# A change to a kernel

A Trainium2 kernel in Tile for eight cores. Each change is traced through the code before it is run; then its result is given, and at the end why.

## The inputs

From the reference program:

~~~python
kernel_name = 'mk_seq_preln_d1_jaxref_r8_2951e1'
_drawn_inputs = setup_float32
def setup_float32(seed: int=0):
    np.random.seed(seed)
    _w = jnp.asarray
    def _L0_attn_setup():
        import jax, jax.numpy as jnp
        import numpy as np
        DIM = 128
        HEADS = 16
        DIM_HEAD = 64
        SCALE = 16.0
        EPS = 1e-05
        def layernorm(x, g):
            mean = jnp.mean(x, axis=-1, keepdims=True)
            var = jnp.var(x, axis=-1, keepdims=True)
            return (x - mean) * jax.lax.rsqrt(var + EPS) * g
        def l2norm(t):
            return t / jnp.maximum(jnp.linalg.norm(t, axis=-1, keepdims=True), 1e-12)
        key = jax.random.key(0)
        ks = jax.random.split(key, 5)
        inner = HEADS * DIM_HEAD
        x = jax.random.normal(ks[0], (2, 256, DIM), dtype=jnp.float32)
        Wq = jax.random.normal(ks[1], (inner, DIM), dtype=jnp.float32) * 0.02
        Wkv = jax.random.normal(ks[2], (2 * DIM_HEAD, DIM), dtype=jnp.float32) * 0.02
        Wout = jax.random.normal(ks[3], (DIM, inner), dtype=jnp.float32) * 0.02
        g1 = jnp.ones((DIM,), dtype=jnp.float32)
        g2 = jnp.ones((DIM,), dtype=jnp.float32)
        return {'x': x, 'g1': g1, 'Wq': Wq, 'Wkv': Wkv, 'Wout': Wout, 'g2': g2}
    _L0_attn_in = _L0_attn_setup()
    def _L0_ffn_setup():
        import jax, jax.numpy as jnp
        import numpy as np
        import math
        N_EXP = 8
        TOP_K = 2
        CAPACITY_FACTOR = 1.25
        def _capacity(num_tokens):
            cap = math.floor(TOP_K * CAPACITY_FACTOR * num_tokens / N_EXP)
            cap += cap % 2
            return int(cap)
        key = jax.random.key(0)
        k1, k2, k3, k4 = jax.random.split(key, 4)
        B, C, d = (4, 128, 128)
        x = jax.random.normal(k1, (B, C, d), dtype=jnp.float32)
        w_g = jax.random.normal(k2, (d, N_EXP), dtype=jnp.float32) * 0.02
        c_fc = jax.random.normal(k3, (N_EXP, d, 4 * d), dtype=jnp.float32) * 0.02
        c_proj = jax.random.normal(k4, (N_EXP, 4 * d, d), dtype=jnp.float32) * 0.02
        return {'x': x, 'w_g': w_g, 'c_fc': c_fc, 'c_proj': c_proj}
    _L0_ffn_in = _L0_ffn_setup()
    _d = {'L0_attn_x': _L0_attn_in['x'], 'L0_attn_g1': _L0_attn_in['g1'], 'L0_attn_Wq': _L0_attn_in['Wq'], 'L0_attn_Wkv': _L0_attn_in['Wkv'], 'L0_attn_Wout': _L0_attn_in['Wout'], 'L0_attn_g2': _L0_attn_in['g2'], 'L0_ffn_w_g': _L0_ffn_in['w_g'], 'L0_ffn_c_fc': _L0_ffn_in['c_fc'], 'L0_ffn_c_proj': _L0_ffn_in['c_proj']}
    _x0 = _d['L0_attn_x']
    _d['L0_attn_x'] = jax.random.normal(jax.random.fold_in(jax.random.key(0), 1), (8, 512, 128), dtype=_x0.dtype)
    del _x0
    return _d
def setup_float32(seed=0):
    import zlib
    import numpy as np
    out = dict(_drawn_inputs(seed))
    spreads = {'L0_attn_g1': (1.0, 0.2), 'L0_attn_g2': (1.0, 0.2)}
    factors = {}
    for name, (base, spread) in spreads.items():
        noise = np.random.default_rng([zlib.crc32(name.encode()), seed]).standard_normal(out[name].shape)
        drawn = base * np.exp(spread * noise) if base else spread * noise
        out[name] = jnp.asarray(drawn.astype(out[name].dtype))
    for name, factor in factors.items():
        out[name] = (out[name] * factor).astype(out[name].dtype)
    return out
def setup_inputs():
    return {k: jnp.asarray(v).astype(jnp.bfloat16) for k, v in setup_float32(0).items()}
~~~

## The kernel

This version passes the check below.

~~~python
import numpy as np
import ml_dtypes
from concourse import mybir
import concourse.bass as bass
BF = mybir.dt.bfloat16
F32 = mybir.dt.float32
I32 = mybir.dt.int32
U32 = mybir.dt.uint32
AF = mybir.ActivationFunctionType
OP = mybir.AluOpType
AX = mybir.AxisListType
EPS = 1e-5
CAP = 1280.0
G8 = [list(range(8))]
S32 = float(2.0 ** 32)
LN2 = float(np.log(2.0))
ORDER = (3, 2, 1, 0)
def input_shard_spec():
    return {"L0_attn_x": (("core_a", "core_b", "hbm"), None, None)}
def _sel():
    sel = np.zeros((32, 8, 128))
    for h in range(16):
        for k in (h, 16 + h):
            sel[k, h // 2, (h % 2) * 64:(h % 2) * 64 + 64] = 1
    return sel.reshape(32, 1024).astype(ml_dtypes.bfloat16)
def _ctab():
    p = np.arange(128)
    ident = np.eye(128)
    tri = (p[None, :] >= p[:, None]).astype(np.float32)
    ones = np.ones((128, 128))
    bd = (p[:, None] // 64 == p[None, :] // 64).astype(np.float32)
    bo = (p[:, None] // 64 == np.arange(2)[None, :]).astype(np.float32)
    return np.concatenate([ident, tri, ones, bd, bo], 1).astype(ml_dtypes.bfloat16)
def kernel(tc, ins, outs):
    nc = tc.nc
    x = ins["L0_attn_x"]
    out = outs[0]
    ctab = nc.inline_tensor(_ctab(), name="ctab")
    seltab = nc.inline_tensor(_sel(), name="seltab")
    c = np.arange(8)
    lt = np.repeat((c[None, :] < c[:, None]).astype(np.float32)[:, :, None], 128, 2)
    lttab = nc.inline_tensor(lt, name="lttab")
    pid = nc.sync.partition_id()
    with (
        tc.sbuf_pool(name="cst", bufs=1) as cst,
        tc.sbuf_pool(name="wrk", bufs=2) as wrk,
        tc.psum_pool(name="pss", bufs=2) as pss,
        tc.psum_pool(name="psv", bufs=1) as psv,
        tc.psum_pool(name="psm", bufs=2) as psm,
        tc.manual_schedule(),
    ):
        call = cst.tile([8, 16], F32, name="call")
        every = [cst.tile([128, 8, 128], BF, name=f"every{b}") for b in range(4)]
        _body(tc, nc, ins, x, out, ctab, seltab, lttab, pid, cst, wrk, pss, psv, psm, call, every)
def _body(tc, nc, ins, x, out, ctab, seltab, lttab, pid, cst, wrk, pss, psv, psm, call, every):
    V, S, P, T, Y = nc.vector, nc.scalar, nc.gpsimd, nc.tensor, nc.sync
    def bank(shape, dt, name):
        return psm.tile(shape, dt, name=name, tag="m")
    xs = cst.tile([128, 4, 128], BF, name="xs")
    xv = x[0].rearrange("(b p) d -> p b d", p=128)
    Y.dma_start(out=xs[:, 3, :], in_=xv[:, 3, :])
    wq = cst.tile([128, 8, 128], BF, name="wq")
    S.dma_start(out=wq[:], in_=ins["L0_attn_Wq"][:, :].rearrange("(p i) d -> p i d", i=8))
    Y.dma_start(out=xs[:, 0:3, :], in_=xv[:, 0:3, :])
    C = cst.tile([128, 514], BF, name="C")
    S.dma_start(out=C[:], in_=ctab[:, :])
    wkv = cst.tile([128, 128], BF, name="wkv")
    Y.dma_start(out=wkv[:], in_=ins["L0_attn_Wkv"][:, :])
    g1 = cst.tile([128, 1], BF, name="g1")
    S.dma_start(out=g1[:], in_=ins["L0_attn_g1"][:].unsqueeze(1))
    S.preload_act_table_set("natural_log_exp_and_others")
    sel_t = cst.tile([32, 8, 128], BF, name="sel")
    Y.dma_start(out=sel_t[:].rearrange("p a b -> p (a b)"), in_=seltab[:, :])
    wo = cst.tile([128, 1024], BF, name="wo")
    Y.dma_start(out=wo[:], in_=ins["L0_attn_Wout"][:, :])
    g2 = cst.tile([128, 128], BF, name="g2")
    Y.dma_start(out=g2[:], in_=ins["L0_attn_g2"][:].partition_broadcast(128))
    wg = cst.tile([128, 8], BF, name="wg")
    Y.dma_start(out=wg[:], in_=ins["L0_ffn_w_g"][:, :])
    L0 = cst.tile([8, 128], F32, name="L0")
    Y.dma_start(out=L0[:], in_=lttab[bass.ds(pid, 1)].rearrange("a c m -> (a c) m"))
    fc = cst.tile([128, 8, 512], BF, name="fc")
    Y.dma_start(out=fc[:], in_=ins["L0_ffn_c_fc"][:, :, :].rearrange("e d f -> d e f"))
    pj = cst.tile([128, 8, 4, 128], BF, name="pj")
    Y.dma_start(out=pj[:], in_=ins["L0_ffn_c_proj"][:, :, :].rearrange("e (p c) d -> p e c d", c=4))
    ident = C[:, 0:128]
    tri = C[:, 128:256]
    ones = C[:, 256:384]
    bd = C[:, 384:512]
    bo = C[:, 512:514]
    ones8 = cst.tile([8, 128], F32, name="ones8")
    V.memset(ones8[:], 1.0)
    bq = cst.tile([128, 3], F32, name="bq")
    V.memset(bq[:, 0:1], 16.0 * LN2)
    V.memset(bq[:, 1:2], 20.0 * LN2)
    V.memset(bq[:, 2:3], float(2.0 ** -63))
    va = cst.tile([128, 4, 65], BF, name="va")
    V.memset(va[:, :, 64:65], 1.0)
    io8 = cst.tile([128, 8], F32, name="io8")
    P.iota(io8[:], pattern=[[1, 8]], base=0, channel_multiplier=0, allow_small_or_imprecise_dtypes=True)
    st = cst.tile([128, 4, 6], F32, name="st")
    mv = cst.tile([128, 4, 2], F32, name="mv")
    rs = cst.tile([128, 4], F32, name="rs")
    xn = cst.tile([128, 4, 128], BF, name="xn")
    xnT = cst.tile([128, 4, 128], BF, name="xnT")
    wqT = cst.tile([128, 8, 128], BF, name="wqT")
    kvT = cst.tile([128, 128], BF, name="kvT")
    woT = cst.tile([128, 8, 128], BF, name="woT")
    def lnstat(b0, b1):
        for b in range(b0, b1):
            V.bn_stats(st[:, b, :], xs[:, b, :])
        for b in range(b0, b1):
            V.bn_aggr(mv[:, b, :], st[:, b, :])
        r = rs[:, b0:b1]
        V.tensor_scalar(r, mv[:, b0:b1, 1], 1.0 + EPS, EPS * EPS, OP.mult, OP.add)
        S.activation(r, r, AF.Ln)
        S.activation(r, r, AF.Exp, scale=-0.5)
    def center(b):
        V.tensor_scalar(xn[:, b, :], xs[:, b, :], mv[:, b, 0:1], rs[:, b:b + 1], OP.subtract, OP.mult)
    lnstat(3, 4)
    g1f = cst.tile([128, 1], F32, name="g1f")
    V.tensor_copy(g1f[:], g1[:])
    t = bank([128, 8, 128], BF, "wqt")
    for i in range(8):
        T.transpose(t[:, i, :], wq[:, i, :], ident)
    tk = bank([128, 128], BF, "wkt")
    T.transpose(tk[:], wkv[:], ident)
    V.tensor_scalar(wqT[:].rearrange("d u (r i e) -> d (u r) i e", r=2, i=8),
                    t[:].rearrange("d i (h e) -> d h i e", h=16), g1f[:], None, OP.mult)
    center(3)
    t = bank([128, 128], BF, "xt3")
    T.transpose(t[:], xn[:, 3, :], ident)
    V.tensor_copy(xnT[:, 3, :], t[:])
    V.tensor_scalar(kvT[:, 0:64].rearrange("d (i e) -> d i e", i=8),
                    tk[:, 0:64].rearrange("d (e i) -> d i e", i=8), g1f[:], None, OP.mult)
    V.tensor_scalar(kvT[:, 64:128], tk[:, 64:128], g1f[:], None, OP.mult)
    qn = [cst.tile([128, 8, 128], BF, name=f"qn{i}") for i in range(4)]
    qps = pss.tile([128, 2, 512], F32, name="q3", tag="s")
    sbs = pss.tile([128, 2, 512], F32, name="b3", tag="s")
    sq3 = wrk.tile([128, 2, 512], BF, name="sq3")
    r3 = cst.tile([128, 2, 512], F32, name="r3")
    for g in range(2):
        for u in range(4):
            T.matmul(qps[:, g, u * 128:(u + 1) * 128], lhsT=wqT[:, 4 * g + u, :], rhs=xnT[:, 3, :], start=True, stop=True)
    for g in range(2):
        S.activation(sq3[:, g, :], qps[:, g, :], AF.Square)
        T.matmul(sbs[:, g, :], lhsT=bd, rhs=sq3[:, g, :], start=True, stop=True)
    lnstat(0, 3)
    for b in range(3):
        center(b)
    t = bank([128, 3, 128], BF, "xt")
    for b in range(3):
        T.transpose(t[:, b, :], xn[:, b, :], ident)
    V.tensor_copy(xnT[:, 0:3, :], t[:])
    kp = bank([128, 4, 128], F32, "kp")
    for b in range(4):
        T.matmul(kp[:, b, :], lhsT=xnT[:, b, :], rhs=kvT[:], start=True, stop=True)
    ks = cst.tile([128, 4, 64], F32, name="ks")
    kr = cst.tile([128, 4, 1], F32, name="kr")
    for g in range(2):
        S.activation(r3[:, g, :], sbs[:, g, :], AF.Ln, scale=256.0 * S32, bias=bq[:, 2:3])
        S.activation(r3[:, g, :], r3[:, g, :], AF.Exp, scale=-0.5, bias=bq[:, 1:2])
        if g == 0:
            S.activation(ks[:], kp[:, :, 0:64], AF.Square)
            V.tensor_reduce(kr[:, :, 0], ks[:], AX.X, OP.add)
            V.tensor_scalar(kr[:, :, 0], kr[:, :, 0], 1e-24, None, OP.max)
            S.activation(kr[:, :, 0], kr[:, :, 0], AF.Ln, scale=S32)
            S.activation(kr[:, :, 0], kr[:, :, 0], AF.Exp, scale=-0.5, bias=bq[:, 0:1])
    kn = cst.tile([128, 4, 2, 64], BF, name="kn")
    V.scalar_tensor_tensor(qn[3][:, 0:4, :].rearrange("p a t -> p (a t)"), r3[:, 0, :], 16e12, qps[:, 0, :], OP.min, OP.mult)
    V.tensor_tensor(kn[:], kp[:, :, 0:64].unsqueeze(2).to_broadcast([128, 4, 2, 64]),
                    kr[:].unsqueeze(2).to_broadcast([128, 4, 2, 64]), OP.mult)
    tkn = bank([128, 4, 128], BF, "tkn")
    kT = cst.tile([128, 4, 128], BF, name="kT")
    for b in (3, 2, 1, 0):
        T.transpose(tkn[:, b, :], kn[:, b].rearrange("p a d -> p (a d)"), ident)
    V.tensor_copy(kT[:], tkn[:])
    V.scalar_tensor_tensor(qn[3][:, 4:8, :].rearrange("p a t -> p (a t)"), r3[:, 1, :], 16e12, qps[:, 1, :], OP.min, OP.mult)
    V.tensor_copy(va[:, :, 0:64], kp[:, :, 64:128])
    x1 = cst.tile([128, 4, 128], F32, name="x1")
    x2T = cst.tile([128, 4, 128], BF, name="x2T")
    m8 = cst.tile([128, 4, 8], F32, name="m8")
    mk = cst.tile([128, 4, 2, 8], BF, name="mk")
    pT = {}
    on = {}
    def wout_prep():
        t = bank([128, 8, 128], BF, "wot")
        for i in range(8):
            T.transpose(t[:, i, :], wo[:, i * 128:(i + 1) * 128], ident)
        V.tensor_copy(woT[:], t[:])
        yield
    def qprep(i):
        qT = wrk.tile([128, 8, 128], BF, name="qT")
        sq = wrk.tile([128, 8, 128], BF, name="sq")
        for g in range(2):
            qp = bank([128, 4, 128], F32, "qp")
            for u in range(4):
                T.matmul(qp[:, u, :], lhsT=wqT[:, 4 * g + u, :], rhs=xnT[:, i, :], start=True, stop=True)
            a = slice(4 * g, 4 * g + 4)
            V.tensor_copy(qT[:, a, :], qp[:])
            P.tensor_tensor(sq[:, a, :], qT[:, a, :], qT[:, a, :], OP.mult)
            yield
        yield
        ss = bank([128, 16], F32, "ss")
        for u in range(8):
            T.matmul(ss[:, 2 * u:2 * u + 2], lhsT=sq[:, u, :], rhs=bo, start=True, stop=True)
        rq = wrk.tile([128, 16], F32, name="rq")
        V.tensor_scalar(rq[:], ss[:], 256.0, 1e-24, OP.mult, OP.max)
        S.activation(rq[:], rq[:], AF.Ln, scale=S32)
        S.activation(rq[:], rq[:], AF.Exp, scale=-0.5, bias=bq[:, 1:2])
        rr = wrk.tile([128, 32], BF, name="rr")
        yield
        V.tensor_copy(rr[:, 0:16], rq[:])
        V.tensor_tensor(rr[:, 16:32], rq[:], rr[:, 0:16], OP.subtract)
        yield
        t = bank([32, 128], BF, "rrt")
        T.transpose(t[:], rr[:], ident)
        rT = wrk.tile([32, 128], BF, name="rT")
        V.tensor_copy(rT[:], t[:])
        yield
        for g in range(2):
            rb = bank([128, 4, 128], F32, "rb")
            for u in range(4):
                T.matmul(rb[:, u, :], lhsT=sel_t[:, 4 * g + u, :], rhs=rT[:], start=True, stop=True)
            V.tensor_tensor(qn[i][:, 4 * g:4 * g + 4, :], qT[:, 4 * g:4 * g + 4, :], rb[:], OP.mult)
            yield
    def pvgroup(i, g):
        pv = psv.tile([128, 2, 512], F32, name="pv", tag="v")
        js = list(range(i - 1, -1, -1)) + [i]
        for hh in range(8):
            u, par = hh // 2, hh % 2
            o = pv[:, hh // 4, (hh % 4) * 65:(hh % 4) * 65 + 65]
            for n, j in enumerate(js):
                T.matmul(o, lhsT=pT[i, g, j][:, par, u, :], rhs=va[:, j, :], start=(n == 0), stop=(n == i))
            if hh % 4 == 3 and hh < 7:
                yield
        pvv = pv[:, :, 0:260].rearrange("p a (h c) -> p a h c", c=65)
        rz = wrk.tile([128, 2, 4, 1], F32, name="rz")
        V.reciprocal(rz[:], pvv[:, :, :, 64:65])
        V.tensor_tensor(on[i][:, 8 * g:8 * g + 8, :].rearrange("p (a h) d -> p a h d", a=2),
                        pvv[:, :, :, 0:64], rz[:].to_broadcast([128, 2, 4, 64]), OP.mult)
        yield
    def rstd(name, var, newton):
        v = wrk.tile([128, 1], F32, name=name)
        V.tensor_scalar(v[:], var, EPS, None, OP.add)
        r = wrk.tile([128, 1], F32, name=name + "r")
        if not newton:
            S.activation(r[:], v[:], AF.Ln)
            S.activation(r[:], r[:], AF.Exp, scale=-0.5)
            return r
        V.tensor_scalar(r[:].bitcast(I32), v[:].bitcast(I32), 1, None, OP.logical_shift_right)
        V.tensor_scalar(r[:].bitcast(I32), r[:].bitcast(I32), -1.0, float(0x5f3759df), OP.mult, OP.add)
        a = wrk.tile([128, 1], F32, name=name + "a")
        for _ in range(3):
            V.scalar_tensor_tensor(a[:], r[:], r[:], v[:], OP.mult, OP.mult)
            V.tensor_scalar(a[:], a[:], -0.5, 1.5, OP.mult, OP.add)
            V.tensor_tensor(r[:], r[:], a[:], OP.mult)
        return r
    def tail(i, newton):
        t = bank([128, 8, 128], BF, "ont")
        onf = on[i][:].rearrange("p h d -> p (h d)")
        for u in range(8):
            T.transpose(t[:, u, :], onf[:, u * 128:(u + 1) * 128], ident)
        oT = wrk.tile([128, 8, 128], BF, name="oT")
        V.tensor_copy(oT[:], t[:])
        yield
        ao = bank([128, 128], F32, "ao")
        for u in range(8):
            T.matmul(ao[:], lhsT=oT[:, u, :], rhs=woT[:, u, :], start=(u == 0), stop=(u == 7))
        s6 = wrk.tile([128, 6], F32, name="s6")
        m2 = wrk.tile([128, 2], F32, name="m2")
        V.bn_stats(s6[:], ao[:])
        V.bn_aggr(m2[:], s6[:])
        tt = wrk.tile([128, 128], F32, name="tt")
        V.scalar_tensor_tensor(tt[:], ao[:], m2[:, 0:1], g2[:], OP.subtract, OP.mult)
        r = rstd("va1", m2[:, 1:2], newton)
        yield
        V.scalar_tensor_tensor(x1[:, i, :], tt[:], r[:, 0:1], xs[:, i, :], OP.mult, OP.add)
        s6 = wrk.tile([128, 6], F32, name="s6")
        m2 = wrk.tile([128, 2], F32, name="m2")
        V.bn_stats(s6[:], x1[:, i, :])
        V.bn_aggr(m2[:], s6[:])
        r = rstd("va2", m2[:, 1:2], newton)
        yield
        x2 = wrk.tile([128, 128], BF, name="x2")
        V.tensor_scalar(x2[:], x1[:, i, :], m2[:, 0:1], r[:, 0:1], OP.subtract, OP.mult)
        yield
        t = bank([128, 128], BF, "x2t")
        T.transpose(t[:], x2[:], ident)
        V.tensor_copy(x2T[:, i, :], t[:])
        yield
        t = bank([128, 8], F32, "lgp")
        T.matmul(t[:], lhsT=x2T[:, i, :], rhs=wg[:], start=True, stop=True)
        lg = wrk.tile([128, 8], F32, name="lg")
        V.tensor_copy(lg[:], t[:])
        ix = wrk.tile([128, 8], U32, name="ix")
        V.max_with_indices(m8[:, i, :], ix[:], lg[:])
        ixf = wrk.tile([128, 2, 1], F32, name="ixf")
        V.tensor_copy(ixf[:, :, 0], ix[:, 0:2])
        V.tensor_tensor(mk[:, i], io8[:].unsqueeze(1).to_broadcast([128, 2, 8]),
                        ixf[:].to_broadcast([128, 2, 8]), OP.is_equal)
        yield
    wt = cst.tile([128, 4, 8], F32, name="wt")
    def routing():
        rk = bank([128, 5, 16], F32, "rk")
        for b in (4, 0, 1, 2, 3):
            last = min(b, 3)
            for bb in range(last + 1):
                T.matmul(rk[:, b, :], lhsT=tri if bb == b else ones,
                         rhs=mk[:, bb].rearrange("p k e -> p (k e)"), start=(bb == 0), stop=(bb == last))
        cnt = cst.tile([1, 16], F32, name="cnt")
        V.tensor_copy(cnt[:], rk[0:1, 4, :])
        rks = cst.tile([128, 4, 16], F32, name="rks")
        V.tensor_copy(rks[:], rk[:, 0:4, :])
        with tc.collective(replica_groups=G8, shared_outs=[call[:]], sems=1) as cc:
            (recv,) = cc.sems
            inc = cc.remote_dma_broadcast_einops(call[:], cnt[:], remote_sem=recv, repeat="R p f -> S (R p) f")
            cc.wait_inc(recv, inc, acquire=[call[:]])
        pr2 = cst.tile([128, 4, 2], F32, name="pr2")
        dv = wrk.tile([128, 4], F32, name="dv")
        V.tensor_tensor(dv[:], m8[:, :, 0], m8[:, :, 1], OP.subtract)
        S.activation(dv[:], dv[:], AF.Tanh, scale=0.5)
        V.tensor_scalar(pr2[:, :, 0], dv[:], 0.5, 0.5, OP.mult, OP.add)
        V.tensor_scalar(pr2[:, :, 1], dv[:], -0.5, 0.5, OP.mult, OP.add)
        yield
        yield
        bs = bank([128, 16], F32, "bs")
        T.matmul(bs[:], lhsT=L0[:], rhs=call[:], start=True, stop=False)
        T.matmul(bs[:, 8:16], lhsT=ones8[:], rhs=call[:, 0:8], start=False, stop=True)
        thr = wrk.tile([128, 1, 16], F32, name="thr")
        V.tensor_scalar(thr[:, 0, :], bs[:], -1.0, CAP, OP.mult, OP.add)
        kpm = wrk.tile([128, 4, 16], F32, name="kpm")
        V.tensor_tensor(kpm[:], rks[:], thr[:].to_broadcast([128, 4, 16]), OP.is_le)
        V.tensor_tensor(kpm[:], kpm[:], mk[:].rearrange("p b k e -> p b (k e)"), OP.mult)
        w1 = wrk.tile([128, 4, 2, 8], F32, name="w1")
        V.tensor_tensor(w1[:], kpm[:].rearrange("p b (k e) -> p b k e", k=2),
                        pr2[:].unsqueeze(3).to_broadcast([128, 4, 2, 8]), OP.mult)
        V.tensor_tensor(wt[:], w1[:, :, 0, :], w1[:, :, 1, :], OP.add)
        yield
    units = []
    for i in ORDER:
        on[i] = cst.tile([128, 16, 64], BF, name=f"on{i}")
        for g in range(2):
            for j in [i] + list(range(i - 1, -1, -1)):
                units.append((i, g, j))
    tasks = []
    def step(n=1):
        for _ in range(n):
            for task in list(tasks):
                try:
                    next(task)
                except StopIteration:
                    tasks.remove(task)
    def scores(un):
        i, g, j = un
        s = pss.tile([128, 2, 512], F32, name="s", tag="s")
        for par in range(2):
            lo = 64 * par
            T.matmul(s[:, par, :], lhsT=kT[lo:lo + 64, j, :],
                     rhs=qn[i][lo:lo + 64, 4 * g:4 * g + 4, :].rearrange("p a t -> p (a t)"), start=True, stop=True)
        return s
    def chain(*gens):
        for gg in gens:
            yield from gg
    sp = scores(units[0])
    qtask = {2: qprep(2)}
    tasks.append(qtask[2])
    step(2)
    tasks.append(wout_prep())
    for n, (i, g, j) in enumerate(units):
        s = sp
        if n + 1 < len(units):
            qt = qtask.pop(units[n + 1][0], None) if units[n + 1][0] != i else None
            if qt is not None:
                for _ in qt:
                    pass
            sp = scores(units[n + 1])
        pt = cst.tile([128, 2, 4, 128], BF, name=f"pT{i}{g}{j}")
        pT[i, g, j] = pt
        S.activation(pt[:].rearrange("p a b t -> p (a b t)"), s[:].rearrange("p a n -> p (a n)"), AF.Exp, scale=16.0)
        if j == i:
            v = pt[:].rearrange("p a b t -> p (a b) t")
            P.affine_select(out=v, in_=v, pattern=[[0, 8], [1, 128]], compare_op=OP.is_ge, fill=0.0,
                            base=0, channel_multiplier=-1)
        step()
        if j == 0 or i == 0:
            if g == 0:
                tasks.append(pvgroup(i, 0))
            else:
                tasks.append(chain(pvgroup(i, 1), tail(i, i < 2)))
        if n in (5, 9):
            qt = qprep(1 if n == 5 else 0)
            tasks.append(qt)
            qtask[1 if n == 5 else 0] = qt
    fcv = fc[:].rearrange("d e (f c) -> d e c f", c=4)
    hT = {}
    def hidden(b, ep):
        s = pss.tile([128, 2, 512], F32, name="h", tag="s")
        for k in range(2):
            for u in range(4):
                T.matmul(s[:, k, u * 128:(u + 1) * 128], lhsT=fcv[:, 2 * ep + k, u, :], rhs=x2T[:, b, :], start=True, stop=True)
        return s
    def gelu(b, ep, s):
        h = cst.tile([128, 2, 4, 128], BF, name=f"hT{b}{ep}")
        hT[b, ep] = h
        S.activation(h[:].rearrange("p a c t -> p (a c t)"), s[:].rearrange("p a n -> p (a n)"), AF.Gelu)
    ob = cst.tile([128, 4, 128], BF, name="ob")
    def combine(b, ep):
        h = hT[b, ep]
        y = bank([128, 2, 128], F32, "y")
        for k in range(2):
            for u in range(4):
                T.matmul(y[:, k, :], lhsT=h[:, k, u, :], rhs=pj[:, 2 * ep + k, u, :], start=(u == 0), stop=(u == 3))
        for k in range(2):
            e = 2 * ep + k
            dst = ob if e == 7 else x1
            V.scalar_tensor_tensor(dst[:, b, :], y[:, k, :], wt[:, b, e:e + 1], x1[:, b, :], OP.mult, OP.add)
    def store(b):
        with tc.collective(replica_groups=G8, shared_outs=[every[b][:]], sems=1) as cc:
            (recv,) = cc.sems
            inc = cc.remote_dma_broadcast_einops(every[b][:], ob[:, b, :], remote_sem=recv, repeat="R p f -> S p R f")
            cc.wait_inc(recv, inc, acquire=[every[b][:]])
        for h in range(2):
            Y.dma_start(out=out[4 * h:4 * h + 4, b * 128:(b + 1) * 128, :].rearrange("r p d -> p r d"),
                        in_=every[b][:, 4 * h:4 * h + 4, :])
    fun = [(b, ep) for b in ORDER for ep in range(4)]
    done = [0]
    def advance(limit):
        while done[0] < limit:
            b, ep = fun[done[0]]
            combine(b, ep)
            done[0] += 1
            if ep == 3:
                store(b)
            return
    tail0 = tasks
    hp = hidden(*fun[0])
    routed = False
    for n, (b, ep) in enumerate(fun):
        s = hp
        gelu(b, ep, s)
        step()
        if n + 1 < len(fun):
            if fun[n + 1][0] < 2:
                while tasks:
                    step()
            hp = hidden(*fun[n + 1])
        if not tasks:
            if not routed:
                tasks.append(routing())
                routed = True
            else:
                for _ in range(2):
                    advance(n)
    while tasks:
        step()
    while done[0] < 16:
        advance(16)
~~~

## The check

Each version is built for the chip and then run in the instruction-level simulator with its race detector on. The run must end, and the outputs must be finite and agree with the reference within bounds. A version can fail by a data race, a semaphore race, a deadlock, NaN or inf, wrong values, a read of memory that it has not written, or a refusal by the build. The simulator fills memory that was never written with NaN and refuses most reads of bytes that still belong to an earlier tile. Tile gives a tile its slot at its first write; tiles of one tag take their slots in the order in which the code first writes them, while other ready work may be reordered; a deadlock over slots is found when the kernel is built. The race detector takes semaphore waits and drains, with what follows from them, as order. Queue order serves between TensorE's matmuls and transposes, except in the row-tile case below; on another engine it does not order a compute instruction's write after an earlier compute instruction's read, whatever the distance. It also counts as data races, when nothing orders them, two engines on one PSUM bank and 32-partition quadrant, reads included; two matmuls from different row tiles of one tiling mode into one bank and quadrant; and two Pool instructions in which different Q7 cores both read or both write the same 16 partitions, the cores being counted from each operand's start partition. A wait on an engine's compute instruction covers its earlier compute instructions. Most reads of SBUF or PSUM bytes last written under another tensor's name are refused, padding included.

## Change 1, to the kernel above

~~~diff
--- before.py
+++ after.py
@@ -25,12 +25,10 @@
     return sel.reshape(32, 1024).astype(ml_dtypes.bfloat16)
 def _ctab():
     p = np.arange(128)
-    ident = np.eye(128)
     tri = (p[None, :] >= p[:, None]).astype(np.float32)
-    ones = np.ones((128, 128))
     bd = (p[:, None] // 64 == p[None, :] // 64).astype(np.float32)
     bo = (p[:, None] // 64 == np.arange(2)[None, :]).astype(np.float32)
-    return np.concatenate([ident, tri, ones, bd, bo], 1).astype(ml_dtypes.bfloat16)
+    return np.concatenate([tri, bd, bo], 1).astype(ml_dtypes.bfloat16)
 def kernel(tc, ins, outs):
     nc = tc.nc
     x = ins["L0_attn_x"]
@@ -59,16 +57,16 @@
     xs = cst.tile([128, 4, 128], BF, name="xs")
     xv = x[0].rearrange("(b p) d -> p b d", p=128)
     Y.dma_start(out=xs[:, 3, :], in_=xv[:, 3, :])
+    S.preload_act_table_set("natural_log_exp_and_others")
+    g1 = cst.tile([128, 1], BF, name="g1")
+    P.dma_start(out=g1[:], in_=ins["L0_attn_g1"][:].unsqueeze(1))
     wq = cst.tile([128, 8, 128], BF, name="wq")
-    S.dma_start(out=wq[:], in_=ins["L0_attn_Wq"][:, :].rearrange("(p i) d -> p i d", i=8))
+    Y.dma_start(out=wq[:], in_=ins["L0_attn_Wq"][:, :].rearrange("(p i) d -> p i d", i=8))
     Y.dma_start(out=xs[:, 0:3, :], in_=xv[:, 0:3, :])
-    C = cst.tile([128, 514], BF, name="C")
-    S.dma_start(out=C[:], in_=ctab[:, :])
     wkv = cst.tile([128, 128], BF, name="wkv")
-    Y.dma_start(out=wkv[:], in_=ins["L0_attn_Wkv"][:, :])
-    g1 = cst.tile([128, 1], BF, name="g1")
-    S.dma_start(out=g1[:], in_=ins["L0_attn_g1"][:].unsqueeze(1))
-    S.preload_act_table_set("natural_log_exp_and_others")
+    S.dma_start(out=wkv[:], in_=ins["L0_attn_Wkv"][:, :])
+    C = cst.tile([128, 258], BF, name="C")
+    Y.dma_start(out=C[:], in_=ctab[:, :])
     sel_t = cst.tile([32, 8, 128], BF, name="sel")
     Y.dma_start(out=sel_t[:].rearrange("p a b -> p (a b)"), in_=seltab[:, :])
     wo = cst.tile([128, 1024], BF, name="wo")
@@ -83,29 +81,38 @@
     Y.dma_start(out=fc[:], in_=ins["L0_ffn_c_fc"][:, :, :].rearrange("e d f -> d e f"))
     pj = cst.tile([128, 8, 4, 128], BF, name="pj")
     Y.dma_start(out=pj[:], in_=ins["L0_ffn_c_proj"][:, :, :].rearrange("e (p c) d -> p e c d", c=4))
-    ident = C[:, 0:128]
-    tri = C[:, 128:256]
-    ones = C[:, 256:384]
-    bd = C[:, 384:512]
-    bo = C[:, 512:514]
+    tri = C[:, 0:128]
+    bd = C[:, 128:256]
+    bo = C[:, 256:258]
+    ones_t = cst.tile([128, 512], BF, name="ones")
+    V.memset(ones_t[:], 1.0)
+    ones = ones_t[:, 0:128]
+    id_t = cst.tile([128, 128], BF, name="ident")
+    P.affine_select(out=id_t[:], in_=ones, pattern=[[1, 128]], compare_op=OP.is_equal, fill=0.0,
+                    base=0, channel_multiplier=-1)
+    ident = id_t[:]
     ones8 = cst.tile([8, 128], F32, name="ones8")
     V.memset(ones8[:], 1.0)
-    bq = cst.tile([128, 3], F32, name="bq")
-    V.memset(bq[:, 0:1], 16.0 * LN2)
-    V.memset(bq[:, 1:2], 20.0 * LN2)
-    V.memset(bq[:, 2:3], float(2.0 ** -63))
+    tiny = cst.tile([128, 1], F32, name="tiny")
+    V.memset(tiny[:], float(2.0 ** -63))
     va = cst.tile([128, 4, 65], BF, name="va")
     V.memset(va[:, :, 64:65], 1.0)
     io8 = cst.tile([128, 8], F32, name="io8")
     P.iota(io8[:], pattern=[[1, 8]], base=0, channel_multiplier=0, allow_small_or_imprecise_dtypes=True)
+    junk = pss.tile([128, 2, 512], F32, name="junk", tag="s")
+    def warm(n):
+        for k in range(n):
+            T.matmul(junk[:, 0, :], lhsT=ones, rhs=ones_t[:], start=True, stop=True)
     st = cst.tile([128, 4, 6], F32, name="st")
     mv = cst.tile([128, 4, 2], F32, name="mv")
     rs = cst.tile([128, 4], F32, name="rs")
     xn = cst.tile([128, 4, 128], BF, name="xn")
     xnT = cst.tile([128, 4, 128], BF, name="xnT")
     wqT = cst.tile([128, 8, 128], BF, name="wqT")
-    kvT = cst.tile([128, 128], BF, name="kvT")
+    kkT = cst.tile([128, 2, 64], BF, name="kkT")
+    vT = cst.tile([128, 64], BF, name="vT")
     woT = cst.tile([128, 8, 128], BF, name="woT")
+    xnTf = xnT[:].rearrange("p b t -> p (b t)")
     def lnstat(b0, b1):
         for b in range(b0, b1):
             V.bn_stats(st[:, b, :], xs[:, b, :])
@@ -117,66 +124,80 @@
         S.activation(r, r, AF.Exp, scale=-0.5)
     def center(b):
         V.tensor_scalar(xn[:, b, :], xs[:, b, :], mv[:, b, 0:1], rs[:, b:b + 1], OP.subtract, OP.mult)
+    warm(7)
     lnstat(3, 4)
     g1f = cst.tile([128, 1], F32, name="g1f")
     V.tensor_copy(g1f[:], g1[:])
     t = bank([128, 8, 128], BF, "wqt")
     for i in range(8):
         T.transpose(t[:, i, :], wq[:, i, :], ident)
-    tk = bank([128, 128], BF, "wkt")
-    T.transpose(tk[:], wkv[:], ident)
-    V.tensor_scalar(wqT[:].rearrange("d u (r i e) -> d (u r) i e", r=2, i=8),
-                    t[:].rearrange("d i (h e) -> d h i e", h=16), g1f[:], None, OP.mult)
     center(3)
-    t = bank([128, 128], BF, "xt3")
-    T.transpose(t[:], xn[:, 3, :], ident)
-    V.tensor_copy(xnT[:, 3, :], t[:])
-    V.tensor_scalar(kvT[:, 0:64].rearrange("d (i e) -> d i e", i=8),
-                    tk[:, 0:64].rearrange("d (e i) -> d i e", i=8), g1f[:], None, OP.mult)
-    V.tensor_scalar(kvT[:, 64:128], tk[:, 64:128], g1f[:], None, OP.mult)
+    tk = bank([128, 2, 128], BF, "wkt")
+    T.transpose(tk[:, 0, :], wkv[:], ident)
+    T.transpose(tk[:, 1, :], xn[:, 3, :], ident)
+    def wq_out(h):
+        V.tensor_scalar(wqT[:, 4 * h:4 * h + 4, :].rearrange("d u (r i e) -> d (u r) i e", r=2, i=8),
+                        t[:, :, 64 * h:64 * h + 64].rearrange("d i (h e) -> d h i e", h=8), g1f[:], None, OP.mult)
+    wq_out(0)
+    V.tensor_copy(xnT[:, 3, :], tk[:, 1, :])
+    V.tensor_scalar(kkT[:].rearrange("d r (i e) -> d r i e", i=8),
+                    tk[:, 0, 0:64].rearrange("d (e i) -> d i e", i=8).unsqueeze(1).to_broadcast([128, 2, 8, 8]),
+                    g1f[:], None, OP.mult)
+    wq_out(1)
+    V.tensor_scalar(vT[:], tk[:, 0, 64:128], g1f[:], None, OP.mult)
+    kkTf = kkT[:].rearrange("p a d -> p (a d)")
     qn = [cst.tile([128, 8, 128], BF, name=f"qn{i}") for i in range(4)]
-    qps = pss.tile([128, 2, 512], F32, name="q3", tag="s")
+    kT = cst.tile([128, 4, 128], BF, name="kT")
+    kTf = kT[:].rearrange("p b t -> p (b t)")
+    qps = psv.tile([128, 2, 512], F32, name="q3", tag="v")
+    kps = bank([128, 512], F32, "kps")
+    sq3 = wrk.tile([128, 2, 512], BF, name="sq3")
+    sqk = wrk.tile([128, 512], BF, name="sqk")
+    r3 = cst.tile([128, 2, 512], F32, name="r3")
+    rk3 = cst.tile([128, 512], F32, name="rk3")
     sbs = pss.tile([128, 2, 512], F32, name="b3", tag="s")
-    sq3 = wrk.tile([128, 2, 512], BF, name="sq3")
-    r3 = cst.tile([128, 2, 512], F32, name="r3")
-    for g in range(2):
+    def q3proj(g):
         for u in range(4):
             T.matmul(qps[:, g, u * 128:(u + 1) * 128], lhsT=wqT[:, 4 * g + u, :], rhs=xnT[:, 3, :], start=True, stop=True)
-    for g in range(2):
-        S.activation(sq3[:, g, :], qps[:, g, :], AF.Square)
-        T.matmul(sbs[:, g, :], lhsT=bd, rhs=sq3[:, g, :], start=True, stop=True)
+    def rinv(o, s_ap, scale):
+        S.activation(o, s_ap, AF.Ln, scale=scale, bias=tiny[:])
+        S.activation(o, o, AF.Exp, scale=-0.5)
+    A = slice(384, 512)
+    B = slice(0, 384)
+    q3proj(0)
+    T.matmul(kps[:, A], lhsT=kkTf, rhs=xnT[:, 3, :], start=True, stop=True)
+    S.activation(sq3[:, 0, :], qps[:, 0, :], AF.Square)
+    S.activation(sqk[:, A], kps[:, A], AF.Square)
+    q3proj(1)
+    T.matmul(sbs[:, 0, :], lhsT=bd, rhs=sq3[:, 0, :], start=True, stop=True)
+    kss = bank([128, 512], F32, "kss")
+    T.matmul(kss[:, A], lhsT=bd, rhs=sqk[:, A], start=True, stop=True)
+    warm(2)
     lnstat(0, 3)
     for b in range(3):
         center(b)
-    t = bank([128, 3, 128], BF, "xt")
+    rinv(r3[:, 0, :], sbs[:, 0, :], 256.0 * S32)
+    rinv(rk3[:, A], kss[:, A], S32)
+    S.activation(sq3[:, 1, :], qps[:, 1, :], AF.Square)
+    T.matmul(sbs[:, 1, :], lhsT=bd, rhs=sq3[:, 1, :], start=True, stop=True)
+    QF, KF = 16e12 * 2.0 ** -20, 1e12 * 2.0 ** -16
+    V.scalar_tensor_tensor(qn[3][:, 0:4, :].rearrange("p a t -> p (a t)"), r3[:, 0, :], QF, qps[:, 0, :], OP.min, OP.mult)
+    V.scalar_tensor_tensor(kTf[:, A], rk3[:, A], KF, kps[:, A], OP.min, OP.mult)
+    t = pss.tile([128, 2, 1024], BF, name="xt", tag="s")
     for b in range(3):
-        T.transpose(t[:, b, :], xn[:, b, :], ident)
-    V.tensor_copy(xnT[:, 0:3, :], t[:])
-    kp = bank([128, 4, 128], F32, "kp")
-    for b in range(4):
-        T.matmul(kp[:, b, :], lhsT=xnT[:, b, :], rhs=kvT[:], start=True, stop=True)
-    ks = cst.tile([128, 4, 64], F32, name="ks")
-    kr = cst.tile([128, 4, 1], F32, name="kr")
-    for g in range(2):
-        S.activation(r3[:, g, :], sbs[:, g, :], AF.Ln, scale=256.0 * S32, bias=bq[:, 2:3])
-        S.activation(r3[:, g, :], r3[:, g, :], AF.Exp, scale=-0.5, bias=bq[:, 1:2])
-        if g == 0:
-            S.activation(ks[:], kp[:, :, 0:64], AF.Square)
-            V.tensor_reduce(kr[:, :, 0], ks[:], AX.X, OP.add)
-            V.tensor_scalar(kr[:, :, 0], kr[:, :, 0], 1e-24, None, OP.max)
-            S.activation(kr[:, :, 0], kr[:, :, 0], AF.Ln, scale=S32)
-            S.activation(kr[:, :, 0], kr[:, :, 0], AF.Exp, scale=-0.5, bias=bq[:, 0:1])
-    kn = cst.tile([128, 4, 2, 64], BF, name="kn")
-    V.scalar_tensor_tensor(qn[3][:, 0:4, :].rearrange("p a t -> p (a t)"), r3[:, 0, :], 16e12, qps[:, 0, :], OP.min, OP.mult)
-    V.tensor_tensor(kn[:], kp[:, :, 0:64].unsqueeze(2).to_broadcast([128, 4, 2, 64]),
-                    kr[:].unsqueeze(2).to_broadcast([128, 4, 2, 64]), OP.mult)
-    tkn = bank([128, 4, 128], BF, "tkn")
-    kT = cst.tile([128, 4, 128], BF, name="kT")
-    for b in (3, 2, 1, 0):
-        T.transpose(tkn[:, b, :], kn[:, b].rearrange("p a d -> p (a d)"), ident)
-    V.tensor_copy(kT[:], tkn[:])
-    V.scalar_tensor_tensor(qn[3][:, 4:8, :].rearrange("p a t -> p (a t)"), r3[:, 1, :], 16e12, qps[:, 1, :], OP.min, OP.mult)
-    V.tensor_copy(va[:, :, 0:64], kp[:, :, 64:128])
+        T.transpose(t[:, 0, b * 128:(b + 1) * 128], xn[:, b, :], ident)
+    V.tensor_copy(xnTf[:, B], t[:, 0, B])
+    T.matmul(kps[:, B], lhsT=kkTf, rhs=xnTf[:, B], start=True, stop=True)
+    def k3fin():
+        S.activation(sqk[:, B], kps[:, B], AF.Square)
+        T.matmul(kss[:, B], lhsT=bd, rhs=sqk[:, B], start=True, stop=True)
+        rinv(rk3[:, B], kss[:, B], S32)
+        V.scalar_tensor_tensor(kTf[:, B], rk3[:, B], KF, kps[:, B], OP.min, OP.mult)
+    def q3fin():
+        rinv(r3[:, 1, :], sbs[:, 1, :], 256.0 * S32)
+        V.scalar_tensor_tensor(qn[3][:, 4:8, :].rearrange("p a t -> p (a t)"), r3[:, 1, :], QF, qps[:, 1, :], OP.min, OP.mult)
+    k3fin()
+    q3fin()
     x1 = cst.tile([128, 4, 128], F32, name="x1")
     x2T = cst.tile([128, 4, 128], BF, name="x2T")
     m8 = cst.tile([128, 4, 8], F32, name="m8")
@@ -184,6 +205,11 @@
     pT = {}
     on = {}
     def wout_prep():
+        vp = bank([128, 4, 64], F32, "vp")
+        for b in range(4):
+            T.matmul(vp[:, b, :], lhsT=xnT[:, b, :], rhs=vT[:], start=True, stop=True)
+        V.tensor_copy(va[:, :, 0:64], vp[:])
+        yield
         t = bank([128, 8, 128], BF, "wot")
         for i in range(8):
             T.transpose(t[:, i, :], wo[:, i * 128:(i + 1) * 128], ident)
@@ -207,7 +233,7 @@
         rq = wrk.tile([128, 16], F32, name="rq")
         V.tensor_scalar(rq[:], ss[:], 256.0, 1e-24, OP.mult, OP.max)
         S.activation(rq[:], rq[:], AF.Ln, scale=S32)
-        S.activation(rq[:], rq[:], AF.Exp, scale=-0.5, bias=bq[:, 1:2])
+        S.activation(rq[:], rq[:], AF.Exp, scale=-0.5)
         rr = wrk.tile([128, 32], BF, name="rr")
         yield
         V.tensor_copy(rr[:, 0:16], rq[:])
@@ -364,9 +390,9 @@
             yield from gg
     sp = scores(units[0])
     qtask = {2: qprep(2)}
+    tasks.append(wout_prep())
     tasks.append(qtask[2])
     step(2)
-    tasks.append(wout_prep())
     for n, (i, g, j) in enumerate(units):
         s = sp
         if n + 1 < len(units):
@@ -377,7 +403,7 @@
             sp = scores(units[n + 1])
         pt = cst.tile([128, 2, 4, 128], BF, name=f"pT{i}{g}{j}")
         pT[i, g, j] = pt
-        S.activation(pt[:].rearrange("p a b t -> p (a b t)"), s[:].rearrange("p a n -> p (a n)"), AF.Exp, scale=16.0)
+        S.activation(pt[:].rearrange("p a b t -> p (a b t)"), s[:].rearrange("p a n -> p (a n)"), AF.Exp, scale=16.0 * 2.0 ** 36)
         if j == i:
             v = pt[:].rearrange("p a b t -> p (a b) t")
             P.affine_select(out=v, in_=v, pattern=[[0, 8], [1, 128]], compare_op=OP.is_ge, fill=0.0,
~~~

### Trace

1. The diff, hunk by hunk.
 - `_ctab` loses ident and ones; `C` becomes [128, 258] (tri, bd, bo).
 - DMAs move: `g1` to the Pool queue, `wq` and `C` to sync, `wkv` to scalar.
 - `ones_t` comes from a memset, `id_t` from `P.affine_select`; `tiny` replaces `bq`.
 - `junk` (tag "s") takes `warm(7)` and later `warm(2)`.
 - `kkT` and `vT` replace `kvT`; `tk` becomes [128, 2, 128]; `wq_out` splits the Wq evacuation.
 - `qps` moves to `psv` tag "v"; `kps` and `kss` are new "m" tiles; `xt` moves to tag "s".
 - k is projected already transposed into `kT`; the V projection moves into `wout_prep`, now queued before `qprep(2)`.
 - The 2^20 and 2^16 factors leave q and k; Exp takes `scale=16.0 * 2.0 ** 36`.

2. Table offsets. The new concatenation is 128 + 128 + 2 = 258 columns, and `tri = C[:, 0:128]`, `bd = C[:, 128:256]`, `bo = C[:, 256:258]` match it. `ones` in `routing` is now `ones_t[:, 0:128]`, bf16, written by the memset before any use. No old `C` slice survives.

3. Does the identity come out right? The affine value is column minus partition, and `compare_op=OP.is_equal, fill=0.0` keeps 1.0 where it is zero. The existing causal mask uses the same sign convention: step 1 along t, multiplier -1, `is_ge` keeps t >= p. So `id_t` is the identity. Both operands are SBUF, which Pool may touch, and both start at partition 0, so each Q7 core keeps its own partitions. The V-to-Pool and Pool-to-TensorE dependencies are on Tile tiles.

4. DMA moves. `P.dma_start(out=g1[:] ...)` is bf16 to bf16, 128 short runs, a plain copy allowed on the software path. The other moves only change the issuing queue; consumers depend on the tiles `wq`, `wkv`, `C`, `g1`, all written before use.

5. PSUM totals: `pss` is 2 x 4 KiB = 4 banks, `psv` 2 banks, `psm` 2 banks, so 8 of 8, unchanged. `xt` at [128, 2, 1024] bf16 is 4096 bytes, the same as [128, 2, 512] fp32.

6. Tag "s", in first-write order: junk (slot 0), b3 (slot 1), xt (slot 0), first score tile (slot 1), second (slot 0). Could `warm(2)` hold junk past xt? It stands before the xt transposes in the code, and junk has no reader, so its release follows TensorE work only. b3's last read is the `rinv` in `q3fin()`, called before `scores(units[0])`. xt's reader is `V.tensor_copy(xnTf[:, B], t[:, 0, B])`, also earlier. No release waits on later code.

7. Tag "m": wqt (0), wkt (1), kps (0), kss (1), vp (0), qp (1), wot (0), qp (1), and so on. kps is first written after `wq_out(1)`, the last reader of wqt. kss comes after the `vT` read of tk. vp needs kps released: its last use is the `kTf[:, B]` product in `k3fin`. The first qp needs kss, last read in the same `k3fin`. `wout_prep` and `qprep` each finish a bank's accesses before yielding where they meet. Tag "v": q3 ends in `q3fin`, before any `pvgroup`. Slots close without a cycle.

8. Queue order under `tc.manual_schedule()`: does any engine meet an instruction whose input is produced later in its own queue? TensorE: warm, wq transposes, tk[:,0], tk[:,1] (needs `center(3)`, already issued), q3proj(0), kps A, q3proj(1), sbs 0, kss A, warm, sbs 1, xt, kps B, kss B. Every producer stands earlier in the text, so textual order is itself a valid execution; no deadlock.

9. The closure `wq_out` reads the outer `t`, later rebound to xt. Both calls, `wq_out(0)` and `wq_out(1)`, precede that rebinding, and the generators have their own local `t`. Half h: wqT rows u = 4h..4h+3 hold heads 8h..8h+7, and `t[:, :, 64*h:64*h+64]` holds p = head*8 + e for the same heads. Shapes agree: [128, 8, 8, 8].

10. Layout of k. `kkT` is d by (r, i, e) from `tk` as (e i) -> i e, the old kvT permutation, doubled by a zero-stride r. matmul gives out[(r, d'), t], 128 rows, equal to the old transpose of the duplicated `kn`. Columns A = 384..511 are block 3, B = 0..383 blocks 0 to 2; together they fill `kT`. `bd` sums each 64-row half, giving the norm on every row. The broadcast input has three free dims, as the old wqT evacuation had.

11. Bank sharing. kps and kss each keep A and B in one bank. Does `start=True` on B destroy A? The Trainium skill's PSUM page says such a matmul clears written-bits over the bank and leaves the other data; nothing accumulates onto A afterwards. VectorE reads kps A while TensorE is next to write kps B: same bank, same tile, and Tile serializes same-bank pairs of two engines within a tensor. qps and sbs halves are whole banks apart (512 fp32 = 2 KiB), so ScalarE on `qps[:, 1, :]` beside VectorE on `qps[:, 0, :]` is on different banks. Score row tiles still go to separate banks by `par`.

12. Scaling. q: 2^40 s under -1/2 power gives 2^-20 s^-1/2, clamp QF = 16e12*2^-20. In `qprep` the factor is S32*256 = 2^40 too, again 2^-20. k: 2^-16, clamp KF = 1e12*2^-16. The product carries 2^-36, undone by 2^36 in Exp for every unit. Values near 2^-20 and 2^-16 are normal in bf16, as is the low half in `rr`. In `rinv`, Ln never sees zero: `bias=tiny[:]` adds 2^-63. The k norm now sums bf16-rounded squares, as block 3's q norm already did, an error well below the bf16 rounding of k itself.

13. V path. `va[:, :, 0:64]` is written at `wout_prep`'s first step; `step(2)` runs before the loop that appends any `pvgroup`, and the second step writes `woT` before any tail. xnT is complete by then. vp is 4 x 64 x 4 = 1024 bytes, in one bank. `vT` holds columns 64..127 in order.

14. Operand rules: each `scalar_tensor_tensor` in the diff has one PSUM input (`qps` or `kps`); bf16 transposes have even unit-step runs; matmul widths 512, 384 and 128 fit a bank. SBUF grows by a few KiB.

15. Weighing: no fault was reached. The riskiest new access is kps B written into a bank whose A half VectorE reads, closed by the shared tile `kps` and its same-bank dependency. Slight numeric drift near routing ties remains. The forecast is a pass.

Verdict before the run: it passes the check (chance of passing: 88 in 100).

### Result

The version passed the check.

## Why change 1 passed

A near version deadlocked:

~~~text
concourse.bass_interp.DeadlockException: Deadlock detected!
Tile xt_246 (needed by I-247, InstMatmult from kernel.py::188) is waiting for a slot of tag 'm' of pool 'psm' (bufs=2); all of that tag's slots are held by kps_203, kss_221.
If the tiles on a line above must be live at the same time, raise bufs= for their tag or give some of them another tag.
Core 0, ins I-248, InstMatmult from kernel.py::188 deadlocked waiting for instruction I-247, InstMatmult from kernel.py::188 to start in instruction I-248
Core 0, ins I-249, InstMatmult from kernel.py::188 deadlocked waiting for instruction I-247, InstMatmult from kernel.py::188 to start in instruction I-249
[cut]
~~~

From that version to this one:

~~~diff
--- before.py
+++ after.py
@@ -145,4 +145,5 @@
                     g1f[:], None, OP.mult)
     wq_out(1)
+    V.tensor_scalar(vT[:], tk[:, 0, 64:128], g1f[:], None, OP.mult)
     kkTf = kkT[:].rearrange("p a d -> p (a d)")
     qn = [cst.tile([128, 8, 128], BF, name=f"qn{i}") for i in range(4)]
@@ -176,21 +177,16 @@
     for b in range(3):
         center(b)
-    V.tensor_scalar(vT[:], tk[:, 0, 64:128], g1f[:], None, OP.mult)
     rinv(r3[:, 0, :], sbs[:, 0, :], 256.0 * S32)
     rinv(rk3[:, A], kss[:, A], S32)
     S.activation(sq3[:, 1, :], qps[:, 1, :], AF.Square)
     T.matmul(sbs[:, 1, :], lhsT=bd, rhs=sq3[:, 1, :], start=True, stop=True)
-    QF, KF = 16e12 * 2.0 ** -20 / 16.0, 1e12 * 2.0 ** -16
+    QF, KF = 16e12 * 2.0 ** -20, 1e12 * 2.0 ** -16
     V.scalar_tensor_tensor(qn[3][:, 0:4, :].rearrange("p a t -> p (a t)"), r3[:, 0, :], QF, qps[:, 0, :], OP.min, OP.mult)
     V.scalar_tensor_tensor(kTf[:, A], rk3[:, A], KF, kps[:, A], OP.min, OP.mult)
-    t = bank([128, 3, 128], BF, "xt")
+    t = pss.tile([128, 2, 1024], BF, name="xt", tag="s")
     for b in range(3):
-        T.transpose(t[:, b, :], xn[:, b, :], ident)
-    V.tensor_copy(xnT[:, 0:3, :], t[:])
+        T.transpose(t[:, 0, b * 128:(b + 1) * 128], xn[:, b, :], ident)
+    V.tensor_copy(xnTf[:, B], t[:, 0, B])
     T.matmul(kps[:, B], lhsT=kkTf, rhs=xnTf[:, B], start=True, stop=True)
-    vp = bank([128, 4, 64], F32, "vp")
-    for b in range(4):
-        T.matmul(vp[:, b, :], lhsT=xnT[:, b, :], rhs=vT[:], start=True, stop=True)
-    V.tensor_copy(va[:, :, 0:64], vp[:])
     def k3fin():
         S.activation(sqk[:, B], kps[:, B], AF.Square)
@@ -210,4 +206,9 @@
     on = {}
     def wout_prep():
+        vp = bank([128, 4, 64], F32, "vp")
+        for b in range(4):
+            T.matmul(vp[:, b, :], lhsT=xnT[:, b, :], rhs=vT[:], start=True, stop=True)
+        V.tensor_copy(va[:, :, 0:64], vp[:])
+        yield
         t = bank([128, 8, 128], BF, "wot")
         for i in range(8):
@@ -390,7 +391,7 @@
     sp = scores(units[0])
     qtask = {2: qprep(2)}
+    tasks.append(wout_prep())
     tasks.append(qtask[2])
     step(2)
-    tasks.append(wout_prep())
     for n, (i, g, j) in enumerate(units):
         s = sp
~~~

The tightest place is slot supply for tag "m", which has two slots. `kps` is live from block 3's k projection and `kss` from the norm matmul after it, both into `k3fin()`: `T.matmul(kps[:, B], ...)` and `T.matmul(kss[:, B], ...)` still write them, and the `scalar_tensor_tensor` in `k3fin()` reads `kps[:, B]`. The kps B matmul needs `xnTf[:, B]`, which is copied out of `xt`. So `xt` must get a PSUM slot while both "m" slots are taken.

The line that provides it is `t = pss.tile([128, 2, 1024], BF, name="xt", tag="s")`. In tag "s" it takes the slot of `junk`, whose last writes (`warm(2)`) stand earlier and which nothing reads.

The near version had `t = bank([128, 3, 128], BF, "xt")`. Its message says `xt_246` waits for tag 'm' of pool 'psm' (bufs=2), with the slots held by `kps_203` and `kss_221`. Those release only after work that needs `xt`, a cycle.

That version also took `vp` from `bank` before `k3fin()`, while the same two tiles were live; it would likely have met the same block next (not run). Here `vp` is allocated in `wout_prep`, after both are finished. The rule comes from the message and the pool sizes in the code.

The trace in hindsight. The forecast was right. Steps 6 and 7 decide it: step 6 gives `xt` junk's slot in tag "s", and step 7 keeps `kps` and `kss` until `k3fin` and gives `vp` a later "m" slot.

Step 7 is loose at "`wout_prep` and `qprep` each finish a bank's accesses before yielding where they meet", but the generators do evacuate each bank before their next yield, so it stands. Recounted: 4 + 2 + 2 banks; 2 x 1024 x 2 = 4096 bytes; -20 - 16 = -36; `vp` 1024 bytes. Step 10 is false as worded: the matmul gives raw k, and only `kT`, after the product with `rk3`, matches the old transpose of `kn`, with the factor 2^16 gone and up to rounding. Step 8's order argument leaves out slots and would have cleared the near version too, so its "no deadlock" needs steps 6 and 7. Those two number the slots as if in rotation, which nothing printed shows: the message has a tile wait until any slot of its tag is free, and `kss` is last read before `kps`, so "vp needs kps released" is unsupported, though the conclusion holds either way. 

The pass settles the doubts over slots and over the shared `kps` bank in the simulator, and the routing-tie drift in step 15 for these inputs; the chip was not run.

To carry over. When a change keeps two PSUM tiles of a two-slot tag live across a later stage, list every tile of that tag first written before their last use, and check that none of them, first written while both are live, feeds the work that frees the two or stands ahead of it in an engine's queue, as `vp` did in the near version.
